# Retimed side work on the Vector engine, with the SP expert loads and stores reordered

A Trainium2 kernel in raw Bass, reviewed for correctness before it was run.

## The reference

~~~python
import numpy as np
import jax
import jax.numpy as jnp
def _softmax(x, axis=-1):
    return jax.nn.softmax(x, axis=axis)
def _gelu(x):
    return jax.nn.gelu(x, approximate=True)
def _silu(x):
    return jax.nn.silu(x)
def _sigmoid(x):
    return jax.nn.sigmoid(x)
def _layernorm(x, axis=-1, eps=1e-05):
    m = jnp.mean(x, axis=axis, keepdims=True)
    v = jnp.var(x, axis=axis, keepdims=True)
    return (x - m) / jnp.sqrt(v + eps)
def _scatter_add(tgt, idx, src, axis=0):
    return tgt.at[idx].add(src)
def _segment_sum(src, seg, n):
    return jax.ops.segment_sum(src, seg, n)
kernel_name = 'mk_macaron_d1_jaxref_r8_0ead74'
def setup_inputs(seed: int=0):
    np.random.seed(seed)
    _w = jnp.asarray
    def _L0_attn_setup():
        import jax, jax.numpy as jnp
        import numpy as np
        D_MODEL = 128
        EXPAND = 2
        D_STATE = 128
        D_CONV = 4
        HEADDIM = 64
        CHUNK = 64
        D_INNER = EXPAND * D_MODEL
        NHEADS = D_INNER // HEADDIM
        CONV_DIM = D_INNER + 2 * D_STATE
        D_IN_PROJ = 2 * D_INNER + 2 * D_STATE + NHEADS
        EPS = 1e-05
        def _segsum(a):
            T = a.shape[-1]
            cs = jnp.cumsum(a, -1)
            ss = cs[..., :, None] - cs[..., None, :]
            mask = jnp.tril(jnp.ones((T, T), dtype=bool))
            return jnp.where(mask, ss, -jnp.inf)
        def _ssd(xdt, A, Bm, Cm):
            b, l, h, p = xdt.shape
            c = l // CHUNK
            xr = xdt.reshape(b, c, CHUNK, h, p)
            Ar = A.reshape(b, c, CHUNK, h).transpose(0, 3, 1, 2)
            Br = Bm.reshape(b, c, CHUNK, -1)
            Cr = Cm.reshape(b, c, CHUNK, -1)
            Acs = jnp.cumsum(Ar, -1)
            Lmat = jnp.exp(_segsum(Ar))
            Y_diag = jnp.einsum('bcln,bcsn,bhcls,bcshp->bclhp', Cr, Br, Lmat, xr)
            decay_states = jnp.exp(Acs[..., -1:] - Acs)
            states = jnp.einsum('bcln,bhcl,bclhp->bchpn', Br, decay_states, xr)
            A_last = jnp.pad(Acs[..., -1], ((0, 0), (0, 0), (1, 0)))
            decay_chunk = jnp.exp(_segsum(A_last))
            states = jnp.concatenate([jnp.zeros_like(states[:, :1]), states], axis=1)
            new_states = jnp.einsum('bhzc,bchpn->bzhpn', decay_chunk, states)
            prev = new_states[:, :-1]
            Y_off = jnp.einsum('bcln,bchpn,bhcl->bclhp', Cr, prev, jnp.exp(Acs))
            return (Y_diag + Y_off).reshape(b, l, h, p)
        key = jax.random.key(seed)
        ks = jax.random.split(key, 8)
        B, L = (4, 256)
        x = jax.random.normal(ks[0], (B, L, D_MODEL), dtype=jnp.float32)
        W_in = jax.random.normal(ks[1], (D_IN_PROJ, D_MODEL), dtype=jnp.float32) * 0.02
        conv_w = jax.random.normal(ks[2], (CONV_DIM, D_CONV), dtype=jnp.float32) * 0.2
        conv_b = jax.random.normal(ks[3], (CONV_DIM,), dtype=jnp.float32) * 0.02
        dt = jax.random.uniform(ks[4], (NHEADS,), minval=0.001, maxval=0.1)
        dt_bias = (dt + jnp.log(-jnp.expm1(-dt))).astype(jnp.float32)
        A_log = jnp.log(jax.random.uniform(ks[5], (NHEADS,), minval=1.0, maxval=16.0)).astype(jnp.float32)
        Dskip = jnp.ones((NHEADS,), dtype=jnp.float32)
        norm_w = jnp.ones((D_INNER,), dtype=jnp.float32)
        W_out = jax.random.normal(ks[6], (D_MODEL, D_INNER), dtype=jnp.float32) * 0.02
        ln_g = jnp.ones((D_MODEL,), dtype=jnp.float32)
        ln_b = jnp.zeros((D_MODEL,), dtype=jnp.float32)
        return {'x': x, 'W_in': W_in, 'conv_w': conv_w, 'conv_b': conv_b, 'dt_bias': dt_bias, 'A_log': A_log, 'Dskip': Dskip, 'norm_w': norm_w, 'W_out': W_out, 'ln_g': ln_g, 'ln_b': ln_b}
    _L0_attn_in = _L0_attn_setup()
    def _L0_ffn_setup():
        import jax, jax.numpy as jnp
        import numpy as np
        HIDDEN = 128
        NUM_EXPERTS = 8
        TOP_K = 2
        B, S = (4, 128)
        key = jax.random.key(seed)
        ks = jax.random.split(key, 8)
        H, E = (HIDDEN, NUM_EXPERTS)
        sc = lambda fan_in: 1.0 / np.sqrt(fan_in)
        x = jax.random.normal(ks[0], (B, S, H), dtype=jnp.float32)
        Wr = jax.random.uniform(ks[1], (H, E), minval=-sc(H), maxval=sc(H), dtype=jnp.float32)
        br = jax.random.uniform(ks[2], (E,), minval=-sc(H), maxval=sc(H), dtype=jnp.float32)
        W1 = jax.random.uniform(ks[3], (E, H, 2 * H), minval=-sc(H), maxval=sc(H), dtype=jnp.float32)
        b1 = jax.random.uniform(ks[4], (E, 2 * H), minval=-sc(H), maxval=sc(H), dtype=jnp.float32)
        W2 = jax.random.uniform(ks[5], (E, 2 * H, H), minval=-sc(2 * H), maxval=sc(2 * H), dtype=jnp.float32)
        b2 = jax.random.uniform(ks[6], (E, H), minval=-sc(2 * H), maxval=sc(2 * H), dtype=jnp.float32)
        return {'x': x, 'Wr': Wr, 'br': br, 'W1': W1, 'b1': b1, 'W2': W2, 'b2': b2}
    _L0_ffn_in = _L0_ffn_setup()
    _d = {'L0_attn_x': _L0_attn_in['x'], 'L0_attn_W_in': _L0_attn_in['W_in'], 'L0_attn_conv_w': _L0_attn_in['conv_w'], 'L0_attn_conv_b': _L0_attn_in['conv_b'], 'L0_attn_dt_bias': _L0_attn_in['dt_bias'], 'L0_attn_A_log': _L0_attn_in['A_log'], 'L0_attn_Dskip': _L0_attn_in['Dskip'], 'L0_attn_norm_w': _L0_attn_in['norm_w'], 'L0_attn_W_out': _L0_attn_in['W_out'], 'L0_attn_ln_g': _L0_attn_in['ln_g'], 'L0_attn_ln_b': _L0_attn_in['ln_b'], 'L0_ffn_Wr': _L0_ffn_in['Wr'], 'L0_ffn_br': _L0_ffn_in['br'], 'L0_ffn_W1': _L0_ffn_in['W1'], 'L0_ffn_b1': _L0_ffn_in['b1'], 'L0_ffn_W2': _L0_ffn_in['W2'], 'L0_ffn_b2': _L0_ffn_in['b2']}
    _x0 = _d['L0_attn_x']
    _d['L0_attn_x'] = jax.random.normal(jax.random.fold_in(jax.random.key(seed), 1), (32, 256, 128), dtype=_x0.dtype)
    del _x0
    return _d
def reference(L0_attn_x, L0_attn_W_in, L0_attn_conv_w, L0_attn_conv_b, L0_attn_dt_bias, L0_attn_A_log, L0_attn_Dskip, L0_attn_norm_w, L0_attn_W_out, L0_attn_ln_g, L0_attn_ln_b, L0_ffn_Wr, L0_ffn_br, L0_ffn_W1, L0_ffn_b1, L0_ffn_W2, L0_ffn_b2):
    def _L0_attn_ref(x, W_in, conv_w, conv_b, dt_bias, A_log, Dskip, norm_w, W_out, ln_g, ln_b):
        import jax, jax.numpy as jnp
        import numpy as np
        D_MODEL = 128
        EXPAND = 2
        D_STATE = 128
        D_CONV = 4
        HEADDIM = 64
        CHUNK = 64
        D_INNER = EXPAND * D_MODEL
        NHEADS = D_INNER // HEADDIM
        CONV_DIM = D_INNER + 2 * D_STATE
        D_IN_PROJ = 2 * D_INNER + 2 * D_STATE + NHEADS
        EPS = 1e-05
        def _segsum(a):
            T = a.shape[-1]
            cs = jnp.cumsum(a, -1)
            ss = cs[..., :, None] - cs[..., None, :]
            mask = jnp.tril(jnp.ones((T, T), dtype=bool))
            return jnp.where(mask, ss, -jnp.inf)
        def _ssd(xdt, A, Bm, Cm):
            b, l, h, p = xdt.shape
            c = l // CHUNK
            xr = xdt.reshape(b, c, CHUNK, h, p)
            Ar = A.reshape(b, c, CHUNK, h).transpose(0, 3, 1, 2)
            Br = Bm.reshape(b, c, CHUNK, -1)
            Cr = Cm.reshape(b, c, CHUNK, -1)
            Acs = jnp.cumsum(Ar, -1)
            Lmat = jnp.exp(_segsum(Ar))
            Y_diag = jnp.einsum('bcln,bcsn,bhcls,bcshp->bclhp', Cr, Br, Lmat, xr)
            decay_states = jnp.exp(Acs[..., -1:] - Acs)
            states = jnp.einsum('bcln,bhcl,bclhp->bchpn', Br, decay_states, xr)
            A_last = jnp.pad(Acs[..., -1], ((0, 0), (0, 0), (1, 0)))
            decay_chunk = jnp.exp(_segsum(A_last))
            states = jnp.concatenate([jnp.zeros_like(states[:, :1]), states], axis=1)
            new_states = jnp.einsum('bhzc,bchpn->bzhpn', decay_chunk, states)
            prev = new_states[:, :-1]
            Y_off = jnp.einsum('bcln,bchpn,bhcl->bclhp', Cr, prev, jnp.exp(Acs))
            return (Y_diag + Y_off).reshape(b, l, h, p)
        B, L, _ = x.shape
        mu = jnp.mean(x, -1, keepdims=True)
        var = jnp.mean((x - mu) ** 2, -1, keepdims=True)
        xn = (x - mu) * jax.lax.rsqrt(var + EPS) * ln_g + ln_b
        zxbcdt = xn @ W_in.T
        z = zxbcdt[..., :D_INNER]
        xBC = zxbcdt[..., D_INNER:D_INNER + CONV_DIM]
        dt_raw = zxbcdt[..., D_INNER + CONV_DIM:]
        xp = jnp.pad(xBC, ((0, 0), (D_CONV - 1, 0), (0, 0)))
        conv = conv_b + sum((xp[:, k:k + L, :] * conv_w[:, k] for k in range(D_CONV)))
        xBC = jax.nn.silu(conv)
        xs = xBC[..., :D_INNER]
        Bm = xBC[..., D_INNER:D_INNER + D_STATE]
        Cm = xBC[..., D_INNER + D_STATE:]
        dt = jax.nn.softplus(dt_raw + dt_bias)
        A = -jnp.exp(A_log)
        xh = xs.reshape(B, L, NHEADS, HEADDIM)
        y = _ssd(xh * dt[..., None], dt * A, Bm, Cm)
        y = y + Dskip[None, None, :, None] * xh
        y = y.reshape(B, L, D_INNER)
        y = y * jax.nn.silu(z)
        y = y * jax.lax.rsqrt(jnp.mean(y * y, -1, keepdims=True) + EPS) * norm_w
        y = y @ W_out.T
        return y + x
    def _L0_ffn_ref(x, Wr, br, W1, b1, W2, b2):
        import jax, jax.numpy as jnp
        import numpy as np
        HIDDEN = 128
        NUM_EXPERTS = 8
        TOP_K = 2
        B, S = (4, 128)
        B_, S_, H = x.shape
        xf = x.reshape(-1, H)
        logits = xf @ Wr + br
        topk_w, topk_idx = jax.lax.top_k(logits, TOP_K)
        topk_w = jax.nn.softmax(topk_w, axis=-1)
        gate = jnp.sum(jax.nn.one_hot(topk_idx, NUM_EXPERTS, dtype=xf.dtype) * topk_w[..., None], axis=1)
        h = jax.nn.relu(jnp.einsum('th,ehf->etf', xf, W1) + b1[:, None, :])
        y = jnp.einsum('etf,efh->eth', h, W2) + b2[:, None, :]
        out = jnp.einsum('te,eth->th', gate, y)
        return out.reshape(B_, S_, H)
    x = L0_attn_x
    x = x + 0.5 * _L0_ffn_ref(_layernorm(x, axis=-1), L0_ffn_Wr, L0_ffn_br, L0_ffn_W1, L0_ffn_b1, L0_ffn_W2, L0_ffn_b2)
    x = x + _L0_attn_ref(_layernorm(x, axis=-1), L0_attn_W_in, L0_attn_conv_w, L0_attn_conv_b, L0_attn_dt_bias, L0_attn_A_log, L0_attn_Dskip, L0_attn_norm_w, L0_attn_W_out, L0_attn_ln_g, L0_attn_ln_b)
    x = x + 0.5 * _L0_ffn_ref(_layernorm(x, axis=-1), L0_ffn_Wr, L0_ffn_br, L0_ffn_W1, L0_ffn_b1, L0_ffn_W2, L0_ffn_b2)
    return x
_drawn_inputs = setup_inputs
def setup_inputs(seed=0):
    import zlib
    import numpy as np
    out = dict(_drawn_inputs(seed))
    spreads = {'L0_attn_Dskip': (1.0, 0.2),
     'L0_attn_norm_w': (1.0, 0.577),
     'L0_attn_ln_g': (1.0, 0.2),
     'L0_attn_ln_b': (0.0, 0.386)}
    factors = {'L0_attn_dt_bias': 8.0, 'L0_attn_A_log': 8.0, 'L0_ffn_b1': 5.118, 'L0_ffn_b2': 2.844}
    for name, (base, spread) in spreads.items():
        noise = np.random.default_rng([zlib.crc32(name.encode()), seed]).standard_normal(out[name].shape)
        drawn = base * np.exp(spread * noise) if base else spread * noise
        out[name] = jnp.asarray(drawn.astype(out[name].dtype))
    for name, factor in factors.items():
        out[name] = (out[name] * factor).astype(out[name].dtype)
    return out
~~~

## The kernel before

This version passed the check below.

Parts that the change does not touch are left out, as marked.

~~~python
from contextlib import ExitStack
import concourse.bass as bass
from concourse import mybir
ALU = mybir.AluOpType
ACT = mybir.ActivationFunctionType
AX = mybir.AxisListType
F32 = mybir.dt.float32
BF16 = mybir.dt.bfloat16
I32 = mybir.dt.int32
ENGINE = mybir.EngineType
P = 128
D = 128
D_INNER = 256
NHEADS = 4
HEADDIM = D_INNER // NHEADS
NSTATE = 128
D_CONV = 4
NEXP = 8
FF = 256
EPS = 1e-5
SEQ = 256
CH = SEQ // P
BW = 4
TW = BW * CH
ROWS_BOUND = (2 * TW * P + NEXP * (P - 1)) // P
PAIRS = 4
RING = 2 * PAIRS
NB = -(-ROWS_BOUND // RING) * RING
ROUNDS = NB // RING
ZCOL, XCOL, DTCOL = 0, D_INNER, 2 * D_INNER + 2 * NSTATE
NPROJ = DTCOL + NHEADS
MAGIC = 0x5F3759DF
HUGE = 3.0e38
class Chain:
# ... lines 35 to 41 left out
    def link(self, ins):
        self.mark(ins)
        yield
        self.settle()
def advance(side, pieces=1):
    for _ in range(pieces):
        next(side, None)
def finish(side):
    for _ in side:
        pass
RSQRT_STEPS = 12
DISPATCH_STEPS = 2 * TW + 1 + RSQRT_STEPS + 30
MIX0_STEPS = 3 * TW + 2 * RSQRT_STEPS + 17
SCAN_STEPS = 2 * BW + 1 + RSQRT_STEPS
COMBINE_STEPS = TW
def build_program(nc, x, w_in_t, conv_w, conv_b, dt_bias, a_log, dskip, norm_w, w_out_t,
                  ln_g, ln_b, wr, br, w1, b1, w2, b2, out):
    n_seq = x.shape[0]
    NT = n_seq * SEQ // P
    NW = NT // TW
# ... lines 62 to 64 left out
    sorted_in = [nc.dram_tensor(f"sorted_in{p}", [NB * P, D], F32, kind="Internal").ap() for p in range(2)]
    sorted_out = [nc.dram_tensor(f"sorted_out{p}", [NB * P, D], F32, kind="Internal").ap() for p in range(2)]
    cs_dram = nc.dram_tensor("cs_rows", [CH * BW * NHEADS, P], F32, kind="Internal").ap()
    with ExitStack() as ctx:
        def sb(name, shape, dt=F32):
            return ctx.enter_context(nc.sbuf_tensor(name, shape, dt))
        def sem(name):
            return ctx.enter_context(nc.semaphore(name))
# ... lines 73 to 84 left out
        w_out_sb = sb("w_out_sb", [P, 2, D])
        conv_w_sb = sb("conv_w_sb", [P, 4, D_CONV])
        conv_b_sb = sb("conv_b_sb", [P, 4])
        dtb_sb = sb("dtb_sb", [P, NHEADS])
# ... lines 89 to 98 left out
        X = sb("X", [P, NT, D])
# ... lines 100 to 165 left out
        bank = [ctx.enter_context(nc.psum_tensor(f"bank{i}", [P, 512], F32)) for i in range(8)]
# ... lines 167 to 175 left out
        fixed_act = sem("fixed_act")
        sp_past = sem("sp_past")
        pool_past = sem("pool_past")
        dve_past = sem("dve_past")
# ... lines 180 to 196 left out
        e_H = per_pass("e_H")
        e_h = per_pass("e_h")
        e_Y = per_pass("e_Y")
        e_y = per_pass("e_y")
        gathered = per_pass("gathered")
        c_chain = per_pass("c_chain")
# ... lines 203 to 241 left out
        WEIGHT_DMAS = 17
        POOL_CONSTS = 10
        def consts_ready(eng):
# ... lines 245 to 247 left out
            eng.wait_ge(fixed_act, 1)
        def step_past(eng, marker):
            eng.sem_inc(marker, 1)
        def expert_of(eng, p, b):
            return nc.values_load(block_expert[0:1, p, b:b + 1], engines=[eng], min_val=0, max_val=NEXP - 1,
                                  skip_runtime_bounds_check_because="the routing's minimum keeps it in 0 to NEXP - 1")
# ... lines 254 to 257 left out
        FIRST, LOOP_FROM, LOOP_TO, LAST = -2, 2, NW - 2, NW + 1
        def has(v):
            return not isinstance(v, int) or 0 <= v < NW
        def count(v):
            return min(max(v, 0), NW) if isinstance(v, int) else v
        def wait_past(eng, semaphore, value):
            if not isinstance(value, int) or value > 0:
                eng.wait_ge(semaphore, value)
        def run_steps(eng, step):
# ... lines 267 to 274 left out
        def _(sp):
            def load_x(v):
                sp.dma_start(X[:, bass.ds(v * TW, TW), :], x_rows[:, bass.ds(v * TW, TW), :]).then_inc(x_loaded, 16)
            load_x(0)
            sp.wait_ge(pool_fill, 1)
            loads = [
                (wr_pad[:, 0:NEXP], wr), (br_sb[:], br.partition_broadcast(P)),
# ... lines 282 to 289 left out
            for dst, src in loads:
                sp.dma_start(dst, src).then_inc(weights_loaded, 16)
            for g in range(2):
                sp.dma_start(dskip_sb[64 * g:64 * g + 64, :], dskip[g].partition_broadcast(64)).then_inc(weights_loaded, 16)
            sp.wait_ge(pool_fill, 2)
            zero = yg[:].rearrange("p k i d -> p (k i) d")
            for p in range(2):
                rows = sorted_in[p].rearrange("(k p) d -> p k d", p=P)
                for a in range(0, NB, 2 * TW):
                    k = min(2 * TW, NB - a)
                    sp.dma_start(rows[:, a:a + k, :], zero[:, 0:k, :]).then_inc(sorted_zeroed, 16)
            load_x(1)
            load_x(2)
            def wait_sp(semaphore, value):
                wait_past(sp, semaphore, value)
                step_past(sp, sp_past)
            def experts_of(p, q):
                return [expert_of(ENGINE.SP, p, 2 * q + a) for a in range(2)]
            def load(p, q, pair_experts):
                s = q % PAIRS
                sp.dma_start(xb[:, 2 * s:2 * s + 2, :],
                             sorted_in[p][q * 2 * P:(q + 1) * 2 * P, :].rearrange("(a p) d -> p a d", p=P)
                             ).then_inc(xb_loaded[p][s], 16)
                for a, e in enumerate(pair_experts):
                    sp.dma_start(w1b[:, 2 * s + a, :], w1_sb[:, bass.ds(e, 1), :]).then_inc(w1_loaded[p][s], 16)
            def store(v, p, q):
                s = q % PAIRS
                sp.wait_ge(e_y[p], v * NB + 2 * q + 2)
                sp.dma_start(sorted_out[p][q * 2 * P:(q + 1) * 2 * P, :].rearrange("(a p) d -> p a d", p=P),
                             yb[:, 2 * s:2 * s + 2, :]).then_inc(y_stored[p][s], 16)
            def sources_ready(v, p):
                wait_sp(d_plan[p], v + 1)
                wait_sp(scattered[p], 256 * (v + 1))
            def first_loads(v, p):
                sources_ready(v, p)
                for q in range(PAIRS):
                    load(p, q, experts_of(p, q))
            def experts(v, p, next_v):
                wait_sp(gathered[p], 256 * v)
                coming = experts_of(p, PAIRS)
                for q in range(NB // 2):
                    ahead = q + PAIRS
                    if ahead == NB // 2 and next_v is not None:
                        sources_ready(next_v, 1 - p)
                        coming = experts_of(1 - p, 0)
                    if ahead < NB // 2 or next_v is not None:
                        wait_sp(e_h[p], v * NB + 2 * q + 2)
                    if ahead < NB // 2:
                        load(p, ahead, coming)
                        if ahead + 1 < NB // 2:
                            coming = experts_of(p, ahead + 1)
                    elif next_v is not None:
                        load(1 - p, ahead - NB // 2, coming)
                        if ahead + 1 < NB // 2 + PAIRS:
                            coming = experts_of(1 - p, ahead + 1 - NB // 2)
                    store(v, p, q)
                    step_past(sp, sp_past)
            def step(k):
                if has(k + 1):
                    if not has(k - 2):
                        first_loads(k + 1, 0)
                    experts(k + 1, 0, None)
                if has(k - 2):
                    wait_sp(c_x[1], TW * (k - 1))
                    sp.dma_start(out_rows[:, bass.ds((k - 2) * TW, TW), :],
                                 X[:, bass.ds((k - 2) * TW, TW), :]).then_inc(out_stored, 16)
                if has(k + 3) and not (isinstance(k, int) and k < 0):
                    load_x(k + 3)
                if has(k - 1):
                    first_loads(k - 1, 1)
                    experts(k - 1, 1, k + 2 if has(k + 2) else None)
            for k in range(FIRST, LOOP_FROM):
                step(k)
            with sp.Fori(LOOP_FROM, LOOP_TO - 1) as k:
                step(k)
            for k in range(LOOP_TO - 1, LAST + 1):
                step(k)
            sp.wait_ge(out_stored, 16 * NW)
        @block.gpsimd
        def _(pool):
            pool.memset(wr_pad[:], 0.0).then_inc(pool_fill, 1)
            pool.memset(yg[:], 0.0).then_inc(pool_fill, 1)
            pool.memset(ident[:], 0.0).then_inc(pool_consts, 1)
# ... lines 373 to 381 left out
            pool.affine_select(out=below_bf[:], in_=ones_bf[:], compare_op=ALU.is_ge, fill=0.0, base=-1,
                               pattern=[[1, P]], channel_multiplier=-1).then_inc(pool_consts, 1)
            def numbers(dst, parts, base, pattern, n):
                if n:
                    pool.wait_ge(pool_fill, 2 + 2 * n)
# ... lines 387 to 389 left out
                pool.tensor_copy(dst, itmp[0:parts, 0:dst.free_size()]).then_inc(pool_fill, 1)
            numbers(expert_rev[:].rearrange("p i e -> p (i e)"), P, NEXP, [[0, TW], [-1, NEXP]], 0)
            numbers(tile_start[:].rearrange("p e j -> p (e j)"), P, 0, [[0, NEXP], [P, TW]], 1)
            numbers(block_no[:].rearrange("p k e -> p (k e)"), 1, 0, [[1, NB], [0, NEXP]], 2)
            pool.memset(not_first[:], 1.0).then_inc(pool_fill, 1)
            pool.wait_ge(pool_fill, 9)
            pool.memset(not_first[:, :, 0:1], 0.0).then_inc(pool_consts, 1)
            pool.wait_ge(sorted_zeroed, 16 * 2 * -(-NB // (2 * TW)))
            def scatter(v, p):
                pool.wait_ge(d_plan[p], v + 1)
                wait_past(pool, e_T[p], v * NB)
                step_past(pool, pool_past)
                for k in range(2):
                    for i in range(TW):
                        pool.indirect_dma_start(
                            out=sorted_in[p], out_offset=bass.IndirectOffsetOnAxis(ap=idx[:, p, k, i:i + 1], axis=0),
                            in_=xn[:, p, i, :], in_offset=None).then_inc(scattered[p], 16)
            def gather(v, p, other):
                for s in range(PAIRS):
                    pool.wait_ge(y_stored[p][s], 16 * ROUNDS * (v + 1))
                wait_past(pool, c_x[p], TW * v)
                wait_past(pool, c_x[1 - p], TW * count(other))
                step_past(pool, pool_past)
                for k in range(2):
                    for i in range(TW):
                        pool.indirect_dma_start(
                            out=yg[:, k, i, :], out_offset=None, in_=sorted_out[p],
                            in_offset=bass.IndirectOffsetOnAxis(ap=idx[:, p, k, i:i + 1], axis=0)).then_inc(gathered[p], 16)
            def step(k):
# ... lines 419 to 428 left out
        def _(act):
# ... lines 430 to 439 left out
            def prepare(v):
# ... lines 441 to 458 left out
                act.dma_start(csb[:].rearrange("p c k l -> p (c k l)"),
                              cs_dram.rearrange("r l -> (r l)").partition_broadcast(P)).then_inc(cs_loaded, 16)
            def experts(v, p, done, side, at):
                for q in range(2):
                    wait_past(act, e_Y[q], NB * done[q])
# ... lines 464 to 468 left out
                def hidden(b):
# ... lines 470 to 472 left out
                    for f in range(2):
                        ins = act.activation(hb[:, b % 2, f, :], bank[2 + b % 2][:, P * f:P * f + P], ACT.Relu,
                                             bias=w1b[:, b % RING, FF + f:FF + f + 1])
                    ins.then_inc(e_h[p], 1)
                take_x(0)
                for b in range(NB):
                    if b + 1 < NB:
                        take_x(b + 1)
                    hidden(b)
                    advance(side, at.count(b))
                finish(side)
            def project(w):
# ... lines 485 to 488 left out
                for q in range(2):
                    for i in range(4):
# ... lines 491 to 494 left out
                        act.activation(acc[:, k % 2, :], bank[k % 4][:], ACT.Identity, bias=conv_b_sb[:, i:i + 1],
                                       scale=conv_w_sb[:, i, D_CONV - 1:D_CONV]).then_inc(p_acc, 1)
                        if k >= 1:
                            silu(k - 1)
# ... lines 499 to 503 left out
            def mixer(w, side):
# ... lines 505 to 523 left out
                project(w)
                advance(side)
                decays(0)
                advance(side)
                wait_past(act, b_x, TW * w)
                for j in range(BW):
# ... lines 530 to 534 left out
                    if j == 1:
                        advance(side)
                take_out(BW - 1)
                finish(side)
            def step(k):
                side = route(k - 1, 1) if has(k - 1) else iter(())
                if has(k + 1):
                    experts(k + 1, 0, (count(k + 1), count(k - 1)), side, ROUTE_AT)
                finish(side)
                side = route(k + 2, 0) if has(k + 2) else iter(())
                if has(k):
                    mixer(k, side)
                finish(side)
                side = prepare(k + 1) if has(k + 1) else iter(())
                if has(k - 1):
                    experts(k - 1, 1, (count(k + 2), count(k - 1)), side, PREPARE_AT)
                finish(side)
            ROUTE_AT = (8, 9, 15)
            PREPARE_AT = (14, 16, 17, 18, 22)
            run_steps(act, step)
        @block.tensor
        def _(pe):
            consts_ready(pe)
            def small_banks_free(plans0, plans1, prepared):
                wait_past(pe, d_plan[0], count(plans0))
                wait_past(pe, d_plan[1], count(plans1))
                wait_past(pe, m_chain, count(prepared) * MIX0_STEPS)
                wait_past(pe, m_csr, count(prepared))
            def route(v, p, used):
                small_banks_free(*used)
# ... lines 565 to 608 left out
            def banks_free(done):
                for q in range(2):
                    wait_past(pe, e_y[q], NB * done[q])
                wait_past(pe, b_o, BW * done[2])
            def experts(v, p, done, side, at):
                banks_free(done)
                pe.wait_ge(d_plan[p], v + 1)
# ... lines 616 to 621 left out
                def up(b):
# ... lines 623 to 625 left out
                    if b >= 2:
                        pe.wait_ge(e_h[p], v * NB + b - 1)
                    for f in range(2):
                        mm = pe.matmul(bank[2 + b % 2][:, P * f:P * f + P], w1b[:, b % RING, P * f:P * f + P],
                                       xbT[:, b % 2, :], start=True, stop=True)
                        if f == 0:
                            numbers[b % 2] = expert_of(ENGINE.PE, p, b)
                    mm.then_inc(e_H[p], 1)
                def down(b):
                    e = numbers[b % 2]
                    pe.wait_ge(e_h[p], v * NB + b + 1)
                    if b >= 2:
                        pe.wait_ge(e_y[p], v * NB + b - 1)
                    for f in range(2):
                        mm = pe.matmul(bank[4 + b % 2][:, 0:P], hb[:, b % 2, f, :],
                                       w2_sb[:, bass.ds(2 * e + f, 1), :].rearrange("p a d -> p (a d)"),
                                       start=(f == 0), stop=(f == 1))
                    mm.then_inc(e_Y[p], 1)
                numbers = [None, None]
                turn_x(0)
                turn_x(1)
                up(0)
                for b in range(NB):
# ... lines 649 to 652 left out
                    if b + 1 < NB:
                        up(b + 1)
                    advance(side, at.count(b))
                down(NB - 1)
                finish(side)
            def mixer(w, done, side):
# ... lines 659 to 694 left out
                def project_out(j):
# ... lines 696 to 704 left out
                    mm.then_inc(b_O, 1)
                advance(side)
                pe.wait_ge(p_silu, 8 * (w + 1))
                pe.wait_ge(p_tap, 8 * (w + 1))
                sources(0)
                advance(side)
                sources(1)
                advance(side)
                outputs(0)
                for j in range(BW):
# ... lines 715 to 719 left out
                    if j == 1:
                        advance(side)
                finish(side)
            def step(k):
                side = route(k - 1, 1, (k + 2, k - 1, k + 1)) if has(k - 1) else iter(())
                if has(k + 1):
                    experts(k + 1, 0, (count(k + 1), count(k - 1), count(k)), side, ROUTE_AT)
                finish(side)
                side = route(k + 2, 0, (k + 2, k, k + 1)) if has(k + 2) else iter(())
                if has(k):
                    mixer(k, (count(k + 2), count(k - 1), count(k)), side)
                finish(side)
                side = prepare(k + 1, (k + 3, k, k + 1)) if has(k + 1) else iter(())
                if has(k - 1):
                    experts(k - 1, 1, (count(k + 2), count(k - 1), count(k + 1)), side, PREPARE_AT)
                finish(side)
            ROUTE_AT = (8, 9, 10, 15)
            PREPARE_AT = (14, 16, 17, 20, 22)
            run_steps(pe, step)
        @block.vector
        def _(dve):
            dve.wait_ge(weights_loaded, 16 * WEIGHT_DMAS)
            dve.wait_ge(fixed_act, 1)
            dve.tensor_scalar(aneg_sb[:], aneg_sb[:], -1.0, None, ALU.mult).then_inc(fixed_dve, 1)
            for m in range(2):
                dve.tensor_scalar(w_out_sb[:, m, :], w_out_sb[:, m, :], normw_sb[:, m:m + 1], None,
                                  ALU.mult).then_inc(fixed_dve, 1)
            consts_ready(dve)
            def rsqrt(ch, bufs):
                v, i, h, t, yi = (b[:] for b in bufs)
                y = yi.bitcast(F32)
                yield from ch.link(dve.tensor_scalar(i, v.bitcast(I32), 1, None, ALU.logical_shift_right))
                yield from ch.link(dve.tensor_scalar(yi, i, -1.0, float(MAGIC), ALU.mult, ALU.add))
                yield from ch.link(dve.tensor_scalar(h, v, -0.5, None, ALU.mult))
                for _ in range(3):
                    yield from ch.link(dve.tensor_tensor(t, y, y, ALU.mult))
# ... lines 756 to 761 left out
            def moments(ch, v):
                for i in range(TW):
                    ch.mark(dve.bn_stats(stats[:, i, :], x_tile(v, i)))
                    yield
                ch.settle()
                step_past(dve, dve_past)
                for i in range(TW):
                    ch.mark(dve.bn_aggr(mv[:, i, :], stats[:, i, :]))
                    yield
                ch.settle()
                yield from ch.link(dve.tensor_scalar(rs_v[:], mv[:, :, 1], EPS, None, ALU.add))
            def over_experts(a):
                return a.unsqueeze(2).broadcast_to([P, TW, NEXP])
            def route(v, p, between):
                if p == 0:
                    dve.wait_ge(x_loaded, 16 * (v + 1))
                    step_past(dve, dve_past)
                ch = Chain(dve, d_chain[p], v * DISPATCH_STEPS)
                yield from moments(ch, v)
                yield from rsqrt(ch, rs)
                y = rs_y[:].bitcast(F32)
                wait_past(dve, scattered[p], 256 * v)
                for i in range(TW):
                    dve.tensor_scalar(xn[:, p, i, :], x_tile(v, i), mv[:, i, 0:1], y[:, i:i + 1],
                                      ALU.subtract, ALU.mult).then_inc(d_xn[p], 1)
                    yield
                for _ in range(15):
                    yield
                dve.wait_ge(d_logits[p], v + 1)
                logits = bank[7][:].rearrange("p (i e) -> p i e", i=TW)[:, :, 0:NEXP]
                yield from ch.link(dve.tensor_tensor(lg[:], logits, br_sb[:].unsqueeze(1).broadcast_to([P, TW, NEXP]),
                                                     ALU.add))
                src = lg
                for k in range(2):
                    yield from ch.link(dve.tensor_reduce(mx[:, 2 * k, :], src[:], AX.X, ALU.max))
                    yield from ch.link(dve.tensor_tensor(sc[:], src[:], over_experts(mx[:, 2 * k, :]), ALU.is_equal))
                    yield from ch.link(dve.tensor_tensor(sc[:], sc[:], expert_rev[:], ALU.mult))
                    yield from ch.link(dve.tensor_reduce(mx[:, 2 * k + 1, :], sc[:], AX.X, ALU.max))
                    yield from ch.link(dve.tensor_tensor(oh[:, k], expert_rev[:], over_experts(mx[:, 2 * k + 1, :]),
                                                         ALU.is_equal))
                    if k == 0:
                        yield from ch.link(dve.scalar_tensor_tensor(lg2[:], oh[:, 0], -HUGE, lg[:], ALU.mult, ALU.add))
                        src = lg2
                dve.tensor_tensor(chosen[:], oh[:, 0], oh[:, 1], ALU.add).then_inc(d_chosen[p], 1)
                dve.tensor_tensor(dm[:], mx[:, 2, :], mx[:, 0, :], ALU.subtract).then_inc(d_margin[p], 1)
                yield
                yield from between
                dve.wait_ge(d_exp[p], v + 1)
                yield from ch.link(dve.tensor_scalar(rs_t[:], ex[:], 2.0, 2.0, ALU.mult, ALU.add))
                yield from ch.link(dve.reciprocal(gate[:, p, 0, :], rs_t[:]))
                ch.mark(dve.tensor_tensor(gate[:, p, 1, :], gate[:, p, 0, :], ex[:], ALU.mult))
                yield
                dve.wait_ge(d_rank[p], v + 1)
                before = bank[6][:, 0:64].rearrange("p (e i) -> p e i", e=NEXP)
# ... lines 816 to 835 left out
                wait_past(dve, gathered[p], 256 * v)
                ch.mark(dve.tensor_scalar(block_expert[0:1, p, :], bsum[:], float(NEXP - 1), None, ALU.min))
                assert ch.k == DISPATCH_STEPS, ch.k
                dve.tensor_copy(idx[:, p], pos[:]).then_inc(d_plan[p], 1)
                dve.wait_ge(d_plan[p], v + 1)
                step_past(dve, dve_past)
            def combine(v, p):
                ch = Chain(dve, c_chain[p], v * COMBINE_STEPS)
# ... lines 844 to 853 left out
                dve.wait_ge(c_x[p], TW * (v + 1))
                step_past(dve, dve_past)
                assert ch.k == COMBINE_STEPS
            def prepare(v):
                ch = Chain(dve, m_chain, v * MIX0_STEPS)
                step_past(dve, dve_past)
                yield from moments(ch, v)
                yield from rsqrt(ch, rs)
# ... lines 862 to 864 left out
                yield from ch.link(dve.tensor_tensor(rs_v[:], rs_t[:], mv[:, :, 1], ALU.mult))
                yield from ch.link(dve.tensor_scalar(rs_v[:], rs_v[:], EPS, None, ALU.add))
                yield from rsqrt(ch, rs)
                yield from ch.link(dve.tensor_tensor(rs_h[:], r1[:], y, ALU.mult))
# ... lines 869 to 872 left out
                yield from ch.link(dve.scalar_tensor_tensor(rs_t[:], mv[:, :, 0], -1.0, r1[:], ALU.mult, ALU.mult))
                yield from ch.link(dve.tensor_scalar(rs_v[:], r1[:], 1.0, None, ALU.add))
                dve.wait_ge(m_u, TW * (v + 1))
                for i in range(TW):
# ... lines 877 to 886 left out
                dve.scalar_tensor_tensor(dta[:], dtx[:], -1.0, dtx[:], ALU.mult, ALU.max).then_inc(m_abs, 1)
                yield
                dve.wait_ge(m_exp, v + 1)
                dve.tensor_scalar(dtu[:], dte[:], 1.0, None, ALU.add).then_inc(m_one, 1)
                yield
                dve.wait_ge(m_one, v + 1)
                ch.mark(dve.reciprocal(dtr[:], dtu[:]))
                yield from ch.link(dve.tensor_scalar(dta[:], dtu[:], -1.0, None, ALU.add))
                yield from ch.link(dve.scalar_tensor_tensor(dta[:], dta[:], -1.0, dte[:], ALU.mult, ALU.add))
                yield from ch.link(dve.tensor_tensor(dta[:], dta[:], dtr[:], ALU.mult))
                dve.wait_ge(m_log, v + 1)
                yield from ch.link(dve.tensor_tensor(dta[:], dta[:], dtl[:], ALU.add))
                yield from ch.link(dve.scalar_tensor_tensor(dt_t[:], dtx[:], 0.0, dta[:], ALU.max, ALU.add))
                dve.tensor_tensor(a_t[:].rearrange("p c j h -> p (c j) h"), dt_t[:].rearrange("p c j h -> p (c j) h"),
                                  aneg_sb[:].unsqueeze(1).broadcast_to([P, CH * BW, NHEADS]), ALU.mult).then_inc(m_a, 1)
                yield
                dve.wait_ge(m_cs, v + 1)
                wait_past(dve, b_decay, 8 * BW * v)
                sums = bank[6][:, 0:CH * BW * NHEADS]
                dve.tensor_copy(cs_t[:], sums).then_inc(m_cst, 1)
                yield from ch.link(dve.tensor_scalar(ncs_t[:].rearrange("p c j h -> p (c j h)"), sums, -1.0, None,
                                                     ALU.mult))
                step_past(dve, dve_past)
                assert ch.k == MIX0_STEPS, ch.k
            def experts(v, p, done, side, rate):
                def rows(b):
                    e = expert_of(ENGINE.DVE, p, b)
                    dve.wait_ge(e_Y[p], v * NB + b + 1)
                    s = b % RING
                    if b % 2 == 0 and b >= RING:
                        dve.wait_ge(y_stored[p][s // 2], 16 * (ROUNDS * v + b // RING))
                    elif b % 2 == 0:
                        for q in range(2):
                            wait_past(dve, y_stored[q][s // 2], 16 * ROUNDS * done[q])
                    dve.tensor_tensor(yb[:, s, :].unsqueeze(1), bank[4 + b % 2][:, 0:P].unsqueeze(1),
                                      b2_sb[:, bass.ds(e, 1), :], ALU.add).then_inc(e_y[p], 1)
                dve.wait_ge(d_plan[p], v + 1)
                step_past(dve, dve_past)
                for b in range(NB):
                    rows(b)
                    advance(side, rate)
                finish(side)
            def mixer(w, side):
                for q in range(2):
                    for i in range(4):
                        k = 4 * q + i
                        dve.wait_ge(p_acc, 8 * w + k + 1)
                        a = acc[:, k % 2, :].rearrange("p (j t) -> p j t", j=2)
                        v = bank[k % 4][:].rearrange("p (j t) -> p j t", j=2)
                        for back in range(1, D_CONV):
                            if back > 1:
                                dve.wait_ge(p_older, 16 * w + 2 * k + back - 1)
                            ins = dve.scalar_tensor_tensor(
                                a[:, :, back:], v[:, :, :SEQ - back], conv_w_sb[:, i, D_CONV - 1 - back:D_CONV - back],
                                a[:, :, back:], ALU.mult, ALU.add)
                            ins.then_inc(p_older if back < D_CONV - 1 else p_tap, 1)
                            advance(side, 2 if back < D_CONV - 1 else 1)
                def weights(j):
                    dve.wait_ge(b_T, BW * w + j + 1)
                    wait_past(dve, b_Y, BW * w + j - 1)
                    dve.tensor_tensor(xdt[:, j % 2], bank[0][:].rearrange("p (c h d) -> p c h d", c=CH, h=NHEADS),
                                      dt_t[:, :, j, :].unsqueeze(3).broadcast_to([P, CH, NHEADS, HEADDIM]),
                                      ALU.mult).then_inc(b_xdt, 1)
                    dve.wait_ge(b_G, BW * w + j + 1)
                    dve.tensor_tensor(gm[:, j % 2].rearrange("p a l -> p (a l)"), bank[1][:, 0:3 * P],
                                      causal[:].rearrange("p a l -> p (a l)"), ALU.mult).then_inc(b_gm, 1)
                    advance(side, 2)
                    dve.wait_ge(b_gm, BW * w + j + 1)
                    dve.wait_ge(b_decay, 8 * (BW * w + j + 1))
                    dec, mixed = decay_view(decay[:, j % 2, :]), decay_view(mix[:, j % 2, :])
                    g = gm[:, j % 2].rearrange("p a l -> p (a l)")
                    for part, cols in ((0, slice(0, SEQ)), (1, slice(SEQ, 3 * P))):
                        n = cols.stop - cols.start
                        dve.scalar_tensor_tensor(mixed[part], dec[part], 1.0,
                                                 g[:, cols].unsqueeze(1).broadcast_to([P, NHEADS, n]),
                                                 ALU.min, ALU.mult).then_inc(b_mix, 1)
                    advance(side, 4)
                def gated(j):
                    dve.wait_ge(b_Y, BW * w + j + 1)
                    wait_past(dve, b_O, BW * w + j - 1)
                    for m in range(2):
                        t = slice(SEQ * j, SEQ * j + SEQ)
                        ch.mark(dve.scalar_tensor_tensor(yz[:, j % 2, m, :], xbc[:, m, t], dskip_sb[:, m:m + 1],
                                                         bank[2 + j % 2][:, SEQ * m:SEQ * m + SEQ], ALU.mult, ALU.add))
                    advance(side, 2)
                    ch.settle()
                    dve.tensor_tensor(yz[:, j % 2], yz[:, j % 2], zs[:, :, SEQ * j:SEQ * j + SEQ],
                                      ALU.mult).then_inc(b_yz, 1)
                    advance(side, 2)
                def squares(j):
                    dve.wait_ge(b_sq, BW * w + j + 1)
                    dve.tensor_tensor(ss[:, j % 2, :], sq[:, j % 2, 0, :], sq[:, j % 2, 1, :],
                                      ALU.add).then_inc(b_ss, 1)
                    advance(side, 2)
                def last_norm():
                    dve.wait_ge(b_o, BW * (w + 1))
                    sums = o_sb[:, :, 2 * D:].rearrange("p j (c e) -> p j c e", c=CH)[:, :, :, 0]
                    yield from ch.link(dve.tensor_scalar(fin_v[:].rearrange("p (j c) -> p j c", j=BW), sums,
                                                         1.0 / D_INNER, EPS, ALU.mult, ALU.add))
                    yield from rsqrt(ch, fin)
                    y = fin_y[:].bitcast(F32)
                    for i in range(TW):
                        dve.scalar_tensor_tensor(x_tile(w, i), o_sb[:, i // CH, D * (i % CH):D * (i % CH) + D],
                                                 y[:, i:i + 1], x_tile(w, i), ALU.mult, ALU.add).then_inc(b_x, 1)
                    dve.wait_ge(b_x, TW * (w + 1))
                    step_past(dve, dve_past)
                ch = Chain(dve, b_chain, w * SCAN_STEPS)
                dve.wait_ge(p_zs, 4 * (w + 1))
                weights(0)
                for j in range(BW):
                    if j + 1 < BW:
                        weights(j + 1)
                    gated(j)
                    squares(j)
                for _ in last_norm():
                    advance(side)
                assert ch.k == SCAN_STEPS, ch.k
                finish(side)
            def step(k):
                idle = iter(range(2 * TW))
                late = combine(k - 2, 1) if has(k - 2) else idle
                side = route(k - 1, 1, late) if has(k - 1) else late
                if has(k + 1):
                    experts(k + 1, 0, (count(k + 1), count(k - 1)), side, 5)
                finish(side)
                idle = iter(range(2 * TW))
                late = combine(k + 1, 0) if has(k + 1) else idle
                side = route(k + 2, 0, late) if has(k + 2) else late
                if has(k):
                    mixer(k, side)
                finish(side)
                side = prepare(k + 1) if has(k + 1) else iter(())
                if has(k - 1):
                    experts(k - 1, 1, (count(k + 2), count(k - 1)), side, 4)
                finish(side)
            run_steps(dve, step)
def kernel(**inputs):
    import numpy as np
    import concourse.bacc as bacc
    from concourse.bass_utils import run_bass_kernel_spmd
    def col(v, m):
        v = np.asarray(v)
        return np.ascontiguousarray(np.moveaxis(v.reshape(m, P, *v.shape[1:]), 0, 1))
    a = {k.removeprefix("L0_"): np.asarray(v) for k, v in inputs.items()}
    arrays = {
        "x": a["attn_x"], "w_in_t": np.ascontiguousarray(a["attn_W_in"].T),
        "conv_w": col(a["attn_conv_w"], 4), "conv_b": col(a["attn_conv_b"], 4),
        "dt_bias": a["attn_dt_bias"], "a_log": a["attn_A_log"], "dskip": np.ascontiguousarray(a["attn_Dskip"].reshape(2, 2).T),
        "norm_w": col(a["attn_norm_w"], 2), "w_out_t": np.ascontiguousarray(a["attn_W_out"].T),
        "ln_g": a["attn_ln_g"].reshape(P, 1), "ln_b": a["attn_ln_b"].reshape(P, 1),
        "wr": a["ffn_Wr"], "br": a["ffn_br"], "w1": a["ffn_W1"],
        "b1": np.ascontiguousarray(a["ffn_b1"].reshape(NEXP, 2, P).transpose(2, 0, 1)),
        "w2": a["ffn_W2"], "b2": a["ffn_b2"],
    }
    nc = bacc.Bacc("TRN2", target_bir_lowering=False, num_devices=1)
    args = {n: nc.dram_tensor(f"in_{n}", v.shape, mybir.dt.from_np(v.dtype), kind="ExternalInput").ap()
            for n, v in arrays.items()}
    out = nc.dram_tensor("out", a["attn_x"].shape, F32, kind="ExternalOutput").ap()
    build_program(nc, out=out, **args)
    result = run_bass_kernel_spmd(nc, [{f"in_{n}": v for n, v in arrays.items()}], core_ids=[0])
    return result.results[0]["out"]
~~~

## The change

The change removes idle slots from the routing generator and replaces fixed advance rates with per-block schedules, so that routing steps are emitted when their inputs are due. It lightens the mixer's early taps and its first two `weights` calls so the critical chain goes first. On the SP queue, each pair is stored before the next pair is loaded, and one wait on `e_y` covers both. The Vector engine also reads each block's expert number one block ahead, to hide the register load.

~~~diff
--- before.py
+++ after.py
@@ -313,9 +313,9 @@
                 for a, e in enumerate(pair_experts):
                     sp.dma_start(w1b[:, 2 * s + a, :], w1_sb[:, bass.ds(e, 1), :]).then_inc(w1_loaded[p][s], 16)
             def store(v, p, q):
                 s = q % PAIRS
-                sp.wait_ge(e_y[p], v * NB + 2 * q + 2)
+                wait_sp(e_y[p], v * NB + 2 * q + 2)
                 sp.dma_start(sorted_out[p][q * 2 * P:(q + 1) * 2 * P, :].rearrange("(a p) d -> p a d", p=P),
                              yb[:, 2 * s:2 * s + 2, :]).then_inc(y_stored[p][s], 16)
             def sources_ready(v, p):
                 wait_sp(d_plan[p], v + 1)
@@ -331,20 +331,17 @@
                     ahead = q + PAIRS
                     if ahead == NB // 2 and next_v is not None:
                         sources_ready(next_v, 1 - p)
                         coming = experts_of(1 - p, 0)
-                    if ahead < NB // 2 or next_v is not None:
-                        wait_sp(e_h[p], v * NB + 2 * q + 2)
+                    store(v, p, q)
                     if ahead < NB // 2:
                         load(p, ahead, coming)
                         if ahead + 1 < NB // 2:
                             coming = experts_of(p, ahead + 1)
                     elif next_v is not None:
                         load(1 - p, ahead - NB // 2, coming)
                         if ahead + 1 < NB // 2 + PAIRS:
                             coming = experts_of(1 - p, ahead + 1 - NB // 2)
-                    store(v, p, q)
-                    step_past(sp, sp_past)
             def step(k):
                 if has(k + 1):
                     if not has(k - 2):
                         first_loads(k + 1, 0)
@@ -784,10 +781,8 @@
                 for i in range(TW):
                     dve.tensor_scalar(xn[:, p, i, :], x_tile(v, i), mv[:, i, 0:1], y[:, i:i + 1],
                                       ALU.subtract, ALU.mult).then_inc(d_xn[p], 1)
                     yield
-                for _ in range(15):
-                    yield
                 dve.wait_ge(d_logits[p], v + 1)
                 logits = bank[7][:].rearrange("p (i e) -> p i e", i=TW)[:, :, 0:NEXP]
                 yield from ch.link(dve.tensor_tensor(lg[:], logits, br_sb[:].unsqueeze(1).broadcast_to([P, TW, NEXP]),
                                                      ALU.add))
@@ -909,9 +904,9 @@
                 step_past(dve, dve_past)
                 assert ch.k == MIX0_STEPS, ch.k
             def experts(v, p, done, side, rate):
                 def rows(b):
-                    e = expert_of(ENGINE.DVE, p, b)
+                    e = numbers[b % 2]
                     dve.wait_ge(e_Y[p], v * NB + b + 1)
                     s = b % RING
                     if b % 2 == 0 and b >= RING:
                         dve.wait_ge(y_stored[p][s // 2], 16 * (ROUNDS * v + b // RING))
@@ -921,11 +916,14 @@
                     dve.tensor_tensor(yb[:, s, :].unsqueeze(1), bank[4 + b % 2][:, 0:P].unsqueeze(1),
                                       b2_sb[:, bass.ds(e, 1), :], ALU.add).then_inc(e_y[p], 1)
                 dve.wait_ge(d_plan[p], v + 1)
                 step_past(dve, dve_past)
+                numbers = [expert_of(ENGINE.DVE, p, 0), None]
                 for b in range(NB):
                     rows(b)
-                    advance(side, rate)
+                    if b + 1 < NB:
+                        numbers[(b + 1) % 2] = expert_of(ENGINE.DVE, p, b + 1)
+                    advance(side, rate[b])
                 finish(side)
             def mixer(w, side):
                 for q in range(2):
                     for i in range(4):
@@ -939,9 +937,10 @@
                             ins = dve.scalar_tensor_tensor(
                                 a[:, :, back:], v[:, :, :SEQ - back], conv_w_sb[:, i, D_CONV - 1 - back:D_CONV - back],
                                 a[:, :, back:], ALU.mult, ALU.add)
                             ins.then_inc(p_older if back < D_CONV - 1 else p_tap, 1)
-                            advance(side, 2 if back < D_CONV - 1 else 1)
+                            if k > 0 or back > 1:
+                                advance(side, 2 if back < D_CONV - 1 else 1)
                 def weights(j):
                     dve.wait_ge(b_T, BW * w + j + 1)
                     wait_past(dve, b_Y, BW * w + j - 1)
                     dve.tensor_tensor(xdt[:, j % 2], bank[0][:].rearrange("p (c h d) -> p c h d", c=CH, h=NHEADS),
@@ -949,9 +948,9 @@
                                       ALU.mult).then_inc(b_xdt, 1)
                     dve.wait_ge(b_G, BW * w + j + 1)
                     dve.tensor_tensor(gm[:, j % 2].rearrange("p a l -> p (a l)"), bank[1][:, 0:3 * P],
                                       causal[:].rearrange("p a l -> p (a l)"), ALU.mult).then_inc(b_gm, 1)
-                    advance(side, 2)
+                    advance(side, 2 if j >= 2 else 0)
                     dve.wait_ge(b_gm, BW * w + j + 1)
                     dve.wait_ge(b_decay, 8 * (BW * w + j + 1))
                     dec, mixed = decay_view(decay[:, j % 2, :]), decay_view(mix[:, j % 2, :])
                     g = gm[:, j % 2].rearrange("p a l -> p (a l)")
@@ -959,9 +958,9 @@
                         n = cols.stop - cols.start
                         dve.scalar_tensor_tensor(mixed[part], dec[part], 1.0,
                                                  g[:, cols].unsqueeze(1).broadcast_to([P, NHEADS, n]),
                                                  ALU.min, ALU.mult).then_inc(b_mix, 1)
-                    advance(side, 4)
+                    advance(side, 4 if j >= 2 else 0)
                 def gated(j):
                     dve.wait_ge(b_Y, BW * w + j + 1)
                     wait_past(dve, b_O, BW * w + j - 1)
                     for m in range(2):
@@ -1006,9 +1005,9 @@
                 idle = iter(range(2 * TW))
                 late = combine(k - 2, 1) if has(k - 2) else idle
                 side = route(k - 1, 1, late) if has(k - 1) else late
                 if has(k + 1):
-                    experts(k + 1, 0, (count(k + 1), count(k - 1)), side, 5)
+                    experts(k + 1, 0, (count(k + 1), count(k - 1)), side, ROUTE_RATE)
                 finish(side)
                 idle = iter(range(2 * TW))
                 late = combine(k + 1, 0) if has(k + 1) else idle
                 side = route(k + 2, 0, late) if has(k + 2) else late
@@ -1016,10 +1015,12 @@
                     mixer(k, side)
                 finish(side)
                 side = prepare(k + 1) if has(k + 1) else iter(())
                 if has(k - 1):
-                    experts(k - 1, 1, (count(k + 2), count(k - 1)), side, 4)
-                finish(side)
+                    experts(k - 1, 1, (count(k + 2), count(k - 1)), side, PREPARE_RATE)
+                finish(side)
+            ROUTE_RATE = [5] * 7 + [2, 0, 0, 0] + [4] * (NB - 11)
+            PREPARE_RATE = [4] * NB
             run_steps(dve, step)
 def kernel(**inputs):
     import numpy as np
     import concourse.bacc as bacc
~~~

## The check

The check is the build for the chip, then a run in the instruction-level simulator with its race detector on. The run must end, and the outputs must be finite and agree with the reference within bounds. The ways it can end:

A. it passes
B. a data race: two accesses to the same memory (SBUF, PSUM or DRAM) that nothing orders, a PSUM bank conflict among them
C. a semaphore race: a wait that different increments can meet, or an increment or clear that is not ordered with a wait and can change what the wait sees
D. deadlock or hang: instructions wait on each other for ever, whether the build finds the cycle, the simulator stops, or the run times out
E. NaN or inf turns up in an output or on the way
F. wrong values: finite, but they differ from the reference by more than the check allows
G. a read of memory that was never written or still holds another tile's data, or an access out of bounds
H. the build refuses the kernel: no space, an operand or instruction that the hardware rules do not allow, or a check of the builder such as low-precision accumulation
I. the chip stops the program with an error

## The review, before the run

Sizes: TW=8, RING=8, NB=24, 12 pairs per pass, NW=8.

**SP reorder.** `load` overwrites `xb` and `w1b` slots that PE (transpose, `up`) and ACT (`bias=w1b[...]`) read.
- The old guard was `e_h >= v*NB+2q+2`. The new one is `wait_sp(e_y[p], v * NB + 2 * q + 2)`.
- `rows(2q+1)` waits on `e_Y`, and `down(2q+1)` waits on `e_h`, so the new guard implies the old one.
- `wait_sp` puts its marker before the store and the loads, so both follow the wait. The dropped trailing `step_past` is covered.
- Progress: pair q+4 needs `e_y` of 2q+2. PE at block b needs about `e_y >= b-4`, while `down(b-1)` already needs b-2. There is no new cycle here.
- The `y_stored` waits in `rows` refer to pairs stored four pairs earlier. Safe.

**Expert number ahead.** The first `expert_of(ENGINE.DVE, p, 0)` comes after the `d_plan` wait and marker. Two alternating values cover use and prefetch. `route` writes the other `p` meanwhile. Safe.

**Route inside experts.** Yields up to the last `xn` write: moments 17, rsqrt 12 (from RSQRT_STEPS), `xn` 8, so 37.
- `ROUTE_RATE` gives 7*5+2 = 37 by block 7, then holds until block 11.
- PE's side runs at 8, 9, 10 and 15. `rows(7)` needs only `down(7)`, which precedes PE's piece at 8. `rows(11)` needs `down(11)`, which comes after the piece at 10.
- `d_chosen` falls at next 50, after `rows(14)`; PE's piece at 15 comes after `down(14)`. Safe.
- Total about 84 yields against 89 slots, and `finish` covers any rest. The chain asserts are unaffected, because the idle yields were never marked.
- `PREPARE_RATE` equals the old 4.

**Route inside the mixer.** This is the place that deserves the least trust.
- Old count: taps 8*5 = 40, `weights(0)` 6, `weights(1)` 6, total 52. That equals 37 + 15 idle yields. The 53rd `next`, which emits `dve.wait_ge(d_logits[p], v + 1)`, therefore fell in `gated(0)`, after both `weights` calls.
- New count: the 15 idles are gone and `weights(0)` and `weights(1)` give 0. The taps give 3 for k=0 and 5 each for k=1..7, total 38. The limit is now 37.
- The 38th `next` is the single advance after `back=3`, k=7. DVE therefore waits for `d_logits[0]` before `weights(0)`.

PE's mixer order is piece 1, the `p_silu`/`p_tap` waits, `sources(0)`, piece 2, `sources(1)`, piece 3, `outputs(0)`.
- PE's route has four pieces against ACT's three. The natural split is two transpose halves (8 fp32 tiles of 128 columns need two banks), then logits, then ranks after `d_chosen`. That puts `d_logits` in piece 3, after `sources(1)`.
- `weights(j)` reads `bank[0]` and `bank[1]` for every j, with no double buffer. `sources(1)` must therefore wait for `weights(0)` through `b_xdt` and `b_gm`.
- The cycle is: DVE waits for logits before `weights(0)`; PE waits for `weights(0)` in `sources(1)` before it can issue the logits. ACT cannot break it.
- It would first occur at k=0, in `mixer(0)` beside `route(2, 0)`. The earlier routes run through `finish` with no mixer around them.

If rsqrt hid one extra yield, the mixer would be fine. `ROUTE_RATE` would then stop one `xn` short through block 10, and PE's second transpose half would block there instead. The one escape is logits in piece 2, in the omitted PE lines. The old tuning to exactly 52 argues against it.

**Other.** Arithmetic, shapes and dtypes are unchanged, and no buffer loses its initialisation. A stall would precede any value error.

Chances: A 19, B 4, C 1, D 72, E 0, F 2, G 1, H 1, I 0.

Forecast: D

## The result

The version deadlocked.

~~~text
DeadlockException: Deadlock detected!
simulate(): machine quiescent with 53 timeline(s) still parked — deadlock:
  core 0 I-16835: parked on SemWait { wait: SyncWait { sync_type: semaphore, id: 118, ant_name: Some("d_logits_pass0"), wait_mode: sem_ge_imm, wait_value: Some(3), wait_reg: None }, receive_overhead_ns: 7 }
  core 0 I-16837: parked on DeviceAcquire { device: Engine { engine: DVE, component: WAIT_STAGE }, role: OTHER, parts: DeviceParts { mask: 65535, mode: 0 } }
  core 0 I-3968: parked on SemWait { wait: SyncWait { sync_type: semaphore, id: 128, ant_name: Some("d_plan_pass0"), wait_mode: sem_ge_imm, wait_value: Some(3), wait_reg: None }, receive_overhead_ns: 8 }
  core 0 I-5274: parked on SemWait { wait: SyncWait { sync_type: semaphore, id: 206, ant_name: Some("b_yz"), wait_mode: sem_ge_imm, wait_value: Some(1), wait_reg: None }, receive_overhead_ns: 8 }
  core 0 I-5276: parked on DeviceAcquire { device: Engine { engine: Activation, component: WAIT_STAGE }, role: OTHER, parts: DeviceParts { mask: 65535, mode: 0 } }
  core 0 I-5277: parked on DeviceAcquire { device: Engine { engine: Activation, component: WAIT_STAGE }, role: OTHER, parts: DeviceParts { mask: 65535, mode: 0 } }
  core 0 I-5278: parked on DeviceAcquire { device: Engine { engine: Activation, component: WAIT_STAGE }, role: OTHER, parts: DeviceParts { mask: 65535, mode: 0 } }
  core 0 I-5279: parked on DeviceAcquire { device: Engine { engine: Activation, component: WAIT_STAGE }, role: OTHER, parts: DeviceParts { mask: 65535, mode: 0 } }
  core 0 I-5280: parked on DeviceAcquire { device: Engine { engine: Activation, component: WAIT_STAGE }, role: OTHER, parts: DeviceParts { mask: 65535, mode: 0 } }
  core 0 I-5281: parked on DeviceAcquire { device: Engine { engine: Activation, component: WAIT_STAGE }, role: OTHER, parts: DeviceParts { mask: 65535, mode: 0 } }
  core 0 I-5282: parked on DeviceAcquire { device: Engine { engine: Activation, component: WAIT_STAGE }, role: OTHER, parts: DeviceParts { mask: 65535, mode: 0 } }
  core 0 I-5283: parked on DeviceAcquire { device: Engine { engine: Activation, component: WAIT_STAGE }, role: OTHER, parts: DeviceParts { mask: 65535, mode: 0 } }
  core 0 I-5291: parked on DeviceAcquire { device: Engine { engine: Activation, component: ISSUE_QUEUE }, role: OTHER, parts: DeviceParts { mask: 65535, mode: 0 } }
  core 0 I-667: parked on SemWait { wait: SyncWait { sync_type: semaphore, id: 128, ant_name: Some("d_plan_pass0"), wait_mode: sem_ge_imm, wait_value: So
~~~

## The repair

A later version passed the same check. Against the failing version:

~~~diff
--- before.py
+++ after.py
@@ -932,30 +932,30 @@
                         a = acc[:, k % 2, :].rearrange("p (j t) -> p j t", j=2)
                         v = bank[k % 4][:].rearrange("p (j t) -> p j t", j=2)
                         for back in range(1, D_CONV):
                             if back > 1:
                                 dve.wait_ge(p_older, 16 * w + 2 * k + back - 1)
                             ins = dve.scalar_tensor_tensor(
                                 a[:, :, back:], v[:, :, :SEQ - back], conv_w_sb[:, i, D_CONV - 1 - back:D_CONV - back],
                                 a[:, :, back:], ALU.mult, ALU.add)
                             ins.then_inc(p_older if back < D_CONV - 1 else p_tap, 1)
-                            if k > 0 or back > 1:
+                            if k > 0:
                                 advance(side, 2 if back < D_CONV - 1 else 1)
                 def weights(j):
                     dve.wait_ge(b_T, BW * w + j + 1)
                     wait_past(dve, b_Y, BW * w + j - 1)
                     dve.tensor_tensor(xdt[:, j % 2], bank[0][:].rearrange("p (c h d) -> p c h d", c=CH, h=NHEADS),
                                       dt_t[:, :, j, :].unsqueeze(3).broadcast_to([P, CH, NHEADS, HEADDIM]),
                                       ALU.mult).then_inc(b_xdt, 1)
                     dve.wait_ge(b_G, BW * w + j + 1)
                     dve.tensor_tensor(gm[:, j % 2].rearrange("p a l -> p (a l)"), bank[1][:, 0:3 * P],
                                       causal[:].rearrange("p a l -> p (a l)"), ALU.mult).then_inc(b_gm, 1)
-                    advance(side, 2 if j >= 2 else 0)
+                    advance(side, 2)
                     dve.wait_ge(b_gm, BW * w + j + 1)
                     dve.wait_ge(b_decay, 8 * (BW * w + j + 1))
                     dec, mixed = decay_view(decay[:, j % 2, :]), decay_view(mix[:, j % 2, :])
                     g = gm[:, j % 2].rearrange("p a l -> p (a l)")
                     for part, cols in ((0, slice(0, SEQ)), (1, slice(SEQ, 3 * P))):
                         n = cols.stop - cols.start
                         dve.scalar_tensor_tensor(mixed[part], dec[part], 1.0,
                                                  g[:, cols].unsqueeze(1).broadcast_to([P, NHEADS, n]),
                                                  ALU.min, ALU.mult).then_inc(b_mix, 1)
~~~

## Which parts matter

Each of these was run through the same check:

- only the part of the repair at lines 941 to 941 (from `if k > 0 or back > 1:`) of the failing version: deadlocked, as before
- only the part of the repair at lines 952 to 952 (from `advance(side, 2 if j >= 2 else 0)`) of the failing version: deadlocked, as before

## Why

**The count.** In `route`, `moments` yields 8 + 8 + 1 = 17 times. `rsqrt` yields 12 times if every one of its `RSQRT_STEPS` is a `link`, and the `xn` loop yields 8 times, which makes 37. The 38th `next` executes `dve.wait_ge(d_logits[p], v + 1)`, now that `for _ in range(15): yield` is gone.

In the failing mixer the taps for `k = 0` give 2 + 1 = 3 advances and those for `k = 1..7` give 5 each, so 38 in all. The 38th is the advance after the last tap. `weights(0)` comes later in the Vector engine's program, after the wait on `p_zs`, so the `d_logits` wait stands in front of it.

Before the change the same wait was the 53rd `next` (37 + 15 idle yields). The taps and two `weights` calls gave 40 + 12 = 52, so it fell in `gated(0)`, after the wait on `b_Y`. That version passed.

**The cycle.** Code order on the Vector engine is: last tap, `d_logits` wait, `weights(0)`, `weights(1)`, `gated(0)`. Code order on the Tensor engine is: `sources(0)`, `advance(side)`, `sources(1)`, `advance(side)`, `outputs(0)`.

Every `weights(j)` reads `bank[0]` and `bank[1]`, so `sources(1)` has to wait until `weights(0)` has read them. The logits matmul is, by inference, in a side piece after that point. The Vector engine waits for the logits, and the Tensor engine waits for `weights(0)`.

**The message.** It shows a wait for `d_logits_pass0` to reach 3, so `v = 2`: `route(2, 0)`, which runs beside `mixer(0)` in step 0. It also shows the wait on `b_yz` at 1, which only `gated(0)` of window 0 satisfies, so the Vector engine stopped before that. The wait on `d_plan_pass0` at 3 follows from the unfinished route.

**The repair.** Both changed lines are needed.
- `if k > 0:` lowers the taps to 35 advances, so the wait leaves the taps.
- `advance(side, 2)` in every `weights` gives advances 36 and 37 in `weights(0)`, which emit the last two `xn` tiles. The 38th falls in `weights(1)`, after its reads of both banks have been issued, so `sources(1)` is no longer held up.

Alone, the second line leaves 38 tap advances and the original cycle, and that run deadlocked.

Alone, the first line gives 35 before `gated(0)`, and the next advances lie behind `dve.wait_ge(b_Y, BW * w + j + 1)`. Six `xn` tiles are out and two are missing. The run deadlocked. The reading that fits is a mirror cycle: a Tensor engine piece ahead of `sources(1)` waits for the missing tiles, while the Vector engine waits on `b_T` in `weights(1)` for `sources(1)`.

On this reading the side work has two bounds. All 37 emitting steps must precede `weights(1)`, and the 38th must not precede `weights(0)`. The repair meets both, which is a cure and not a silenced check.

**Kept by the repair.** The removed idle yields and the zero advances are part of the count above, yet not all of them had to be undone. The repair keeps the SP reorder, the expert number read ahead, `ROUTE_RATE`, `PREPARE_RATE`, the removed idle yields and `advance(side, 4 if j >= 2 else 0)`, and it passes.

**Not settled.** The bodies of the Tensor engine's `route` and `sources`, and part of `rsqrt`, are left out. The printed message breaks off without a line that can be tied to the Tensor engine. Which piece holds the logits, and the semaphore that blocks `sources(1)`, are inferred. The message of the partial runs is not shown.

## On a chip

It would very likely hang on a chip as well, since the cycle is made of real semaphore waits in the engines' program order and not of a checker rule. This rests on the code and on the Trainium skill, page "Debugging Trainium Hangs", which lists an unsatisfiable set of semaphore waits as a usual cause of kernel hangs; no chip run is shown.

## The review in hindsight

The review named the fault and chose the right letter. The deciding step was counting `next` calls instead of reading the rates as harmless tuning: "taps give 3 for k=0 and 5 each for k=1..7, total 38. The limit is now 37." It then set that stop against the Tensor engine's order, using the single copies of `bank[0]` and `bank[1]`.

It also placed the event correctly, at `mixer(0)` beside `route(2, 0)`. The tool's waits for `d_logits_pass0` to reach 3 and `b_yz` to reach 1 confirm this.

It stated openly that the piece holding the logits was inferred. The deadlock supports that inference, because logits in piece 2 would have let the Tensor engine go on.

The review gave only the upper bound on advances before `weights(0)`. The partial run with 35 shows that a lower bound before `weights(1)` exists too. The forecast did not need it, but a repair drawn from the review alone could have missed it.

## What to carry to other kernels

When side work is interleaved by a generator, count its yields up to each blocking wait and count the advances the host code gives before each of its own steps. Compare that with the other engine's order: the wait must not come before the work that lets that engine reach the producer, and the inputs it needs must be emitted early enough. Removing idle yields or changing an advance rate moves such waits, so recount both bounds. In the runs here, advancing too far and advancing too little each ended in a deadlock.
